# A change to a kernel

A Trainium2 kernel in raw Bass. Each change is traced through the code before it is run; then its result is given, and at the end why.

## The kernel

This version passes the check below. Parts that the changes do not touch are left out, as marked.

~~~python
from contextlib import ExitStack
import concourse.bass as bass
from concourse import mybir
ALU = mybir.AluOpType
ACT = mybir.ActivationFunctionType
X_AXIS = mybir.AxisListType.X
F32 = mybir.dt.float32
BF16 = mybir.dt.bfloat16
I32 = mybir.dt.int32
U32 = mybir.dt.uint32
U16 = mybir.dt.uint16
P = 128
HID = 64
EPS = 1e-5
GT = 8
REC = HID + 4
ROW0, ROW1, PLACE, TYPE = HID, HID + 1, HID + 2, HID + 3
PER_BANK = 512 // REC
def gnn_kernel(nc, x, src, dst, edge_attr, edge_type, W1e, b1e, W2e, b2e, W1n, b1n, W2n, b2n,
               rel_w, rel_root, rel_b, out):
    N = x.shape[0]
    E, ED = edge_attr.shape
    R = rel_w[0].shape[0]
    NB = -(-N // P)
    NP = NB * P
    LAST = N - (NB - 1) * P
    EP = 125
    EC = E // EP
# ... lines 29 to 44 stand in the diff
        def sb(name, shape, dt=F32):
            return ctx.enter_context(nc.sbuf_tensor(name, shape, dt))
        def ps(name, shape, dt=F32):
            return ctx.enter_context(nc.psum_tensor(name, shape, dt))
        def sem(name):
            return ctx.enter_context(nc.semaphore(name))
        ident = sb("ident", [P, P])
        ident_b = sb("ident_b", [P, P], BF16)
        ones = sb("ones", [P, P])
        before = sb("before", [P, P])
        iota_i = sb("iota_i", [P, P], I32)
# ... lines 56 to 66 stand in the diff
        b1e_all = sb("b1e_all", [P, HID])
        w2e = sb("w2e", [HID + 1, P])
        w1n = sb("w1n", [P, HID])
        w2n = sb("w2n", [HID, HID])
# ... lines 71 to 76 stand in the diff
        hn = sb("hn", [P, NB, HID])
        cat = sb("cat", [P, NP])
        dst_terms = sb("dst_terms", [P, BANKS, 512])
        terms_flat = dst_terms[:].rearrange("p a b -> p (a b)")
        deg = sb("deg", [P, 4, NB])
        stat = sb("stat", [P, 4, NB])
        arena1 = sb("arena1", [P, 10240])
        arena2 = sb("arena2", [P, 8 * EC + 1664])
        in_block = arena1[0:EP, 0:NB * EC // 2].bitcast(BF16).rearrange("p (k e) -> p k e", k=NB)
# ... lines 86 to 91 stand in the diff
        block_f, rank, slot_f = (edge_row(k) for k in range(4, 7))
        slot_i = edge_row(7, I32)
# ... lines 94 to 102 stand in the diff
        tiles_end = sb("tiles_end", [P, NB])
        first_slot = sb("first_slot", [P, NB])
        passed = sb("passed", [P, GT, NB - 1])
        off_f = sb("off_f", [P, GT])
        off_i = sb("off_i", [P, GT], I32)
# ... lines 108 to 128 stand in the diff
        def bank_view(t, c, a, b):
            n = len(bank_blocks(c))
            return t[:, c, 0:n * REC].rearrange("p (i w) -> p i w", w=REC)[:, :, a:b]
        pool_step = sem("pool_step")
        consts_made = sem("consts_made")
# ... lines 134 to 136 left out
        rel_in = sem("rel_in")
# ... lines 138 to 144 left out
        src_terms_out = sem("src_terms_out")
# ... lines 146 to 171 left out
        ea_turned = sem("ea_turned")
        ea_t_out = sem("ea_t_out")
        term_e_mm = sem("term_e_mm")
# ... lines 175 to 182 stand in the diff
        onehot_turned = sem("onehot_turned")
        onehot_out = sem("onehot_out")
        onehot_t_out = sem("onehot_t_out")
        terms_gathered = sem("terms_gathered")
        z_ready = sem("z_ready")
# ... lines 188 to 204 stand in the diff
            for t, a in ((dst_i, dst), (src_i, src), (type_i, edge_type)):
                sp.dma_start(t, a.rearrange("(p e) -> p e", p=EP)).then_inc(edges_in, 16)
            sp.wait_ge(zeroed, 1)
            sp.dma_start(xn[:, 0:NB - 1, :],
                         x[0:(NB - 1) * P, :].rearrange("(b p) f -> p b f", p=P)).then_inc(x_in, 16)
            sp.dma_start(xn[0:LAST, NB - 1, :], x[(NB - 1) * P:N, :]).then_inc(x_in, 16)
            attr = edge_attr.rearrange("(p e) f -> p (e f)", p=EP)
            def load_attr(g, s):
                sp.wait_ge(ea_turned, g + 1)
                sp.dma_start(ea[s][:], attr[:, bass.ds(g * P, P)]).then_inc(ea_in[s], 16)
            def store_table0(l):
                sp.wait_ge(src_terms_out, CH * (l + 1))
                sp.dma_start(table0.rearrange("(b p) f -> p b f", p=P), hn[:]).then_inc(table_stored, 16)
            store_table0(0)
            sp.wait_ge(off_ready, 1)
            sp.dma_start(offsets[0:1, :], off_i[0:NG, :]).then_inc(offsets_in, 16)
            with sp.Fori(0, EG // 2) as i:
                for s in range(2):
# ... lines 223 to 228 stand in the diff
                if l >= LAYERS:
                    k = l - LAYERS
# ... lines 231 to 242 stand in the diff
                         hn[:, 0:NB - 1, :]).then_inc(stored, 16)
            sp.dma_start(out[(NB - 1) * P:N, :], hn[0:LAST, NB - 1, :]).then_inc(stored, 16)
            sp.wait_ge(stored, 32)
        @block.gpsimd
        def _(pool):
            pool.memset(ident[:], 0.0).then_inc(pool_step, 1)
# ... lines 249 to 254 stand in the diff
            pool.affine_select(out=before[:], in_=ones[:], compare_op=ALU.is_gt, fill=0.0,
                               base=0, pattern=[[1, P]], channel_multiplier=-1).then_inc(consts_made, 1)
            pool.wait_ge(recs_blank, 16)
            with pool.Fori(0, EG // 2) as i:
                for s in range(2):
                    pool.wait_ge(rec_made, 3 * (2 * i + s) + 9)
                    pool.sem_inc(scatter_go, 1)
                    for j in range(GT):
                        pool.indirect_dma_start(
                            recs, bass.IndirectOffsetOnAxis(ap=addr_out[s][:, j:j + 1].bitcast(U32), axis=0),
                            rec_out[s][:, j, :], None).then_inc(rec_stored[s], 16)
            for l in range(2 * LAYERS):
# ... lines 267 to 281 stand in the diff
        def _(act):
            act.wait_ge(zeroed, 1)
            for i in range(GT):
                act.dma_start(we8[ED * i:ED * (i + 1), i, :], W1e[2 * HID:2 * HID + ED, :]).then_inc(weights_in, 16)
# ... lines 286 to 293 left out
            act.dma_start(b2n_c[:], b2n.rearrange("(f a) -> f a", a=1)).then_inc(weights_in, 16)
            act.dma_start(recs_by_group, no_edge[:].rearrange("p j w -> p (j w)").unsqueeze(1)
                          .to_broadcast([P, NG, GT * REC])).then_inc(recs_blank, 16)
# ... lines 297 to 302 stand in the diff
                    w = P * len(chunk(c))
                    act.wait_ge(turn_mm, CH * t + c + 1)
                    act.copy(cat[0:HID, 512 * c:512 * c + w], work[c % 2][0:HID, 0:w]).then_inc(turn_out, 1)
            def source_terms(l):
                for c in range(CH):
                    n = len(chunk(c))
                    act.wait_ge(term_mm, CH * l + c + 1)
                    act.copy(hn[:, 4 * c:4 * c + n, :],
                             work[c % 4][:, 0:P * n].rearrange("p (b w) -> p b w", b=n)[:, :, 0:HID]
                             ).then_inc(src_terms_out, 1)
            turn_state(0)
            source_terms(0)
            for q in (ea_t_out, onehot_out, onehot_t_out):
                act.sem_inc(q, 2)
            with act.Fori(0, EG // 2) as i:
                for s in range(2):
                    g = 2 * i + s
                    act.wait_ge(ea_turned, done(g))
                    act.wait_ge(term_e_mm, reusable(g))
                    act.copy(ea_t[s][:], work[s][:, 0:EP]).then_inc(ea_t_out, 1)
            for l in range(2 * LAYERS):
                if 0 < l < LAYERS:
                    source_terms(l)
                if l >= LAYERS:
                    k = l - LAYERS
# ... lines 328 to 330 left out
                                       scale=1.0 / HID).then_inc(sd_ready, 1)
                    turn_state(1 + k)
# ... lines 333 to 350 stand in the diff
                        act.wait_ge(mean_turned, CH * l + c + 1)
                        act.copy(mean_t[:, 512 * c:512 * c + w], work[c % 2][0:HID + 1, 0:w]).then_inc(mean_t_out, 1)
                    for c in range(CH):
                        w = P * len(chunk(c))
                        act.wait_ge(agg_mm, CH * l + c + 1)
                        act.copy(cat[HID:P, 512 * c:512 * c + w], work[2 + c % 2][HID:P, 0:w]).then_inc(agg_out, 1)
                    for c in range(CH):
                        w = P * len(chunk(c))
                        act.wait_ge(hidden_mm, CH * l + c + 1)
                        act.activation(hidden[:, 512 * c:512 * c + w], work[c % 2][0:HID, 0:w], ACT.Silu,
                                       bias=b1n_c[:, 0:1]).then_inc(hidden_out, 1)
            act.wait_ge(var_ready, 2)
            act.activation(stat[:, 2, :], stat[:, 1, :], ACT.Sqrt, bias=eps[:, 0:1],
# ... lines 364 to 370 stand in the diff
                    if c >= 2:
                        pe.wait_ge(turn_out, CH * t + c - 1)
                    for m, b in enumerate(chunk(c)):
                        ins = pe.transpose(work[c % 2][0:HID, m * P:(m + 1) * P], nodes[:, b, :], ident[:])
                    ins.then_inc(turn_mm, 1)
            def terms(l):
                for c in range(CH):
                    if c >= 4:
                        pe.wait_ge(src_terms_out, CH * l + c - 3)
                        pe.wait_ge(dst_terms_out, CH * l + c - 3)
                    for m, b in enumerate(chunk(c)):
                        ins = pe.matmul(work[c % 4][:, m * P:(m + 1) * P], cat[0:HID, b * P:(b + 1) * P],
                                        w_ab[:], start=True, stop=True)
                    ins.then_inc(term_mm, 1)
            turn_state(0, xn)
            pe.wait_ge(turn_out, CH)
# ... lines 387 to 389 left out
            pe.wait_ge(src_terms_out, CH)
            pe.wait_ge(dst_terms_out, CH)
# ... lines 392 to 398 stand in the diff
                    g = 2 * i + s
                    pe.wait_ge(ea_in[s], 16 * (i + 1))
                    pe.wait_ge(ea_t_out, reusable(g))
                    pe.transpose(work[s][:, 0:EP], ea[s][:], ident[0:EP, 0:EP]).then_inc(ea_turned, 1)
                    pe.wait_ge(ea_t_out, done(g))
                    pe.wait_ge(rec_made, 3 * g + 1)
                    pe.matmul(work[2 + s][0:EP, :], ea_t[s][:], we8[:].rearrange("p i f -> p (i f)"),
                              start=True, stop=True).then_inc(term_e_mm, 1)
            pe.wait_ge(offsets_in, 16)
            pe.wait_ge(consts_cast, 1)
            pe.wait_ge(rec_made, 3 * EG + 6)
            for l in range(2 * LAYERS):
                if 0 < l < LAYERS:
                    pe.wait_ge(state_ready, CH * l)
                    terms(l)
                if l < LAYERS:
                    pe.wait_ge(src_terms_out, CH * (l + 1))
                    pe.wait_ge(dst_terms_out, CH * (l + 1))
# ... lines 417 to 423 stand in the diff
                                pe.wait_ge(back_out, c - 1)
                            for m, b in enumerate(range(8 * c, min(8 * c + 8, NB))):
                                ins = pe.transpose(work[c % 2][:, m * HID:(m + 1) * HID],
                                                   cat[0:HID, b * P:(b + 1) * P], ident[0:HID, 0:HID])
                            ins.then_inc(back_mm, 1)
# ... lines 429 to 431 left out
                    turn_state(1 + k, x1 if k == 0 else hn)
                    pe.wait_ge(turn_out, CH * (2 + k))
                    for b in range(NB):
                        if b >= 4:
                            pe.wait_ge(y_out, NB * k + b - 3)
                            pe.wait_ge(root_out, NB * k + b - 3)
                        pe.matmul(work[b % 4][:, 0:(R + 1) * HID], cat[0:HID, b * P:(b + 1) * P],
# ... lines 439 to 463 stand in the diff
                    w = REC if l < LAYERS else HID
                    for j in range(GT):
                        ins = pe.matmul(sums[:, bass.ds(off[j], w)], onehot[s][:, j, :], msg[s][:, j, 0:w],
                                        start=False, stop=True, skip_group_check=True)
# ... lines 468 to 474 stand in the diff
                        if c >= 2:
                            pe.wait_ge(mean_t_out, CH * l + c - 1)
                        for m, b in enumerate(chunk(c)):
                            ins = pe.transpose(work[c % 2][0:HID + 1, m * P:(m + 1) * P], mean_n[:, b, :], ident[:])
                        ins.then_inc(mean_turned, 1)
                    for c in range(CH):
                        w = P * len(chunk(c))
                        pe.wait_ge(mean_t_out, CH * l + c + 1)
                        if c >= 2:
                            pe.wait_ge(agg_out, CH * l + c - 1)
                        pe.matmul(work[2 + c % 2][:, 0:w], w2e[:], mean_t[:, 512 * c:512 * c + w],
                                  start=True, stop=True).then_inc(agg_mm, 1)
                    for c in range(CH):
                        w = P * len(chunk(c))
                        pe.wait_ge(agg_out, CH * l + c + 1)
                        if c >= 2:
                            pe.wait_ge(hidden_out, CH * l + c - 1)
                        pe.matmul(work[c % 2][0:HID, 0:w], w1n[:], cat[:, 512 * c:512 * c + w],
                                  start=True, stop=True).then_inc(hidden_mm, 1)
                    for c in range(CH):
                        w = P * len(chunk(c))
                        pe.wait_ge(hidden_out, CH * l + c + 1)
                        if c >= 2:
                            pe.wait_ge(state_ready, CH * l + c - 1)
# ... lines 499 to 501 left out
        def _(dve):
            steps = [0]
            def step(ins):
                steps[0] += 1
                ins.then_inc(dve_step, 1)
                dve.wait_ge(dve_step, steps[0])
            for t in (xn[:, NB - 1, :], we8[:], w2e[:], no_edge[:]):
# ... lines 509 to 511 left out
            dve.memset(ones_e[:], 1.0)
            step(dve.memset(block_step[:], float(REC)))
# ... lines 514 to 523 stand in the diff
                for c in range(CH):
                    dve.wait_ge(src_terms_out, CH * l + c + 1)
                    for m, b in enumerate(chunk(c)):
                        at = REC * (b % PER_BANK)
                        ins = dve.tensor_copy(dst_terms[:, b // PER_BANK, at:at + HID],
                                              work[c % 4][:, m * P + HID:(m + 1) * P])
                    ins.then_inc(dst_terms_out, 1)
            destination_terms(0)
            dve.wait_ge(edges_in, 48)
            step(dve.tensor_scalar(part_i, dst_i, 7, None, ALU.logical_shift_right))
            step(dve.tensor_copy(block_f, part_i))
# ... lines 535 to 540 left out
            for k in range(NB):
                ins = dve.tensor_scalar(in_block[:, k, :], block_f, float(k), None, ALU.is_equal, ALU.add,
                                        accum_out=count[:, k:k + 1])
            ins.then_inc(counted, 1)
# ... lines 545 to 550 left out
            step(dve.tensor_scalar(first_slot[:], first_slot[:], float(P), -1.0, ALU.mult, ALU.add))
            step(dve.tensor_tensor(first_slot[0:EP, :], first_slot[0:EP, :], work[0][0:EP, 0:NB], ALU.add))
            assert steps[0] == RANKED
            step(dve.tensor_tensor(passed[:], tile_f[:].unsqueeze(2).to_broadcast([P, GT, NB - 1]),
                                   tiles_end[:, 0:NB - 1].unsqueeze(1).to_broadcast([P, GT, NB - 1]), ALU.is_ge))
            step(dve.tensor_tensor(passed[:], passed[:],
                                   block_step[:].unsqueeze(1).to_broadcast([P, GT, NB - 1]), ALU.mult))
            step(dve.tensor_reduce(off_f[:], passed[:], X_AXIS, ALU.add))
            dve.tensor_copy(off_i[:], off_f[:]).then_inc(off_ready, 1)
            for k in range(NB):
                step(dve.tensor_tensor_scan(rank, ones_e[0:EP, :], in_block[:, k, :], first_slot[0:EP, k:k + 1],
# ... lines 562 to 572 stand in the diff
                    dve.wait_ge(rec_stored[s], 16 * GT * i)
                dve.tensor_tensor(rec_out[s][:, :, 0:HID],
                                  work[2 + s][0:EP, :].rearrange("p (j f) -> p j f", j=GT),
                                  b1e_all[0:EP, :].unsqueeze(1).to_broadcast([EP, GT, HID]),
                                  ALU.add).then_inc(rec_made, 1)
                dve.tensor_copy(rec_out[s][:, :, HID:REC].bitcast(I32),
                                meta_i[:, bass.ds(GT * g, GT), :]).then_inc(rec_made, 1)
                dve.tensor_copy(addr_out[s][:], addr[:, bass.ds(GT * g, GT)]).then_inc(rec_made, 1)
            dve.sem_inc(rec_made, 6)
            for s in range(2):
                make_records(s, 0, s, True)
# ... lines 584 to 591 stand in the diff
                step(dve.tensor_tensor(v, v, stat[:, 0, :].unsqueeze(2).to_broadcast([P, NB, HID]), ALU.subtract))
                step(dve.tensor_tensor(res[:], v, v, ALU.mult))
                dve.tensor_reduce(stat[:, 1, :], res[:], X_AXIS, ALU.add).then_inc(var_ready, 1)
                dve.wait_ge(sd_ready, t)
                step(dve.reciprocal(stat[:, 3, :], stat[:, 2, :]))
                dve.tensor_tensor(res[:], v, stat[:, 3, :].unsqueeze(2).to_broadcast([P, NB, HID]),
                                  ALU.mult).then_inc(normed, 1)
            for l in range(2 * LAYERS):
                if 0 < l < LAYERS:
                    destination_terms(l)
                if l >= LAYERS:
                    k = l - LAYERS
                    if k == 0:
                        for c in range(-(-NB // 8)):
                            n = min(8, NB - 8 * c)
                            dve.wait_ge(back_mm, c + 1)
                            dve.tensor_tensor(v[:, 8 * c:8 * c + n, :],
                                              work[c % 2][:, 0:n * HID].rearrange("p (b f) -> p b f", b=n),
# ... lines 610 to 661 stand in the diff
                        bs = bank_blocks(c)
                        ins = dve.tensor_reduce(deg[:, 0, bs[0]:bs[-1] + 1], bank_view(sums_v, c, HID, REC),
                                                X_AXIS, ALU.add)
                    step(ins)
                    dve.tensor_scalar(mean_n[:, :, HID], deg[:, 0, :], 1.0, None, ALU.min)
                    step(dve.tensor_scalar(deg[:, 1, :], deg[:, 0, :], 1.0, None, ALU.max))
                    step(dve.reciprocal(deg[:, 2, :], deg[:, 1, :]))
                    for c in range(BANKS):
                        bs = bank_blocks(c)
                        ins = dve.tensor_tensor(mean_n[:, bs[0]:bs[-1] + 1, 0:HID], bank_view(sums_v, c, 0, HID),
                                                deg[:, 2, bs[0]:bs[-1] + 1].unsqueeze(2)
                                                .to_broadcast([P, len(bs), HID]), ALU.mult)
                        if l == LAYERS - 1:
                            ins = dve.tensor_scalar(bank_view(dst_terms, c, HID, REC), bank_view(sums_v, c, HID, REC),
                                                    1.0, None, ALU.max)
                    if l == LAYERS - 1:
                        step(ins)
                        for c in range(BANKS):
                            ins = dve.reciprocal(bank_view(dst_terms, c, HID, REC), bank_view(dst_terms, c, HID, REC))
                    ins.then_inc(mean_ready, 1)
                    for c in range(CH):
                        w = P * len(chunk(c))
                        dve.wait_ge(delta_mm, CH * l + c + 1)
                        at = cat[0:HID, 512 * c:512 * c + w]
                        dve.scalar_tensor_tensor(out=at, in0=work[2 + c % 2][0:HID, 0:w], scalar=b2n_c[:, 0:1],
                                                 in1=at, op0=ALU.add, op1=ALU.add).then_inc(state_ready, 1)
                else:
                    to = v if k == LAYERS - 1 else hn[:]
                    for c in range(BANKS):
                        bs = bank_blocks(c)
                        ins = dve.tensor_tensor(to[:, bs[0]:bs[-1] + 1, :], bank_view(sums_v, c, 0, HID),
                                                root[:, bs[0]:bs[-1] + 1, :], ALU.add)
                    step(ins)
                    if k < LAYERS - 1:
                        dve.tensor_scalar(hn[:], hn[:], 0.0, None, ALU.max).then_inc(layer_out, 1)
# ... lines 697 to 718 left out
~~~

## The check

Each version is built for the chip and then run in the instruction-level simulator with its race detector on. The run must end, and the outputs must be finite and agree with the reference within bounds. A version can fail by a data race, a semaphore race, a deadlock, NaN or inf, wrong values, a read of memory that it has not written, or a refusal by the build. The simulator fills memory that was never written with NaN and refuses most reads of bytes that still belong to an earlier tile. The race detector takes semaphore waits and drains, with what follows from them, as order. Queue order serves between TensorE's matmuls and transposes, except in the row-tile case below; on another engine it does not order a compute instruction's write after an earlier compute instruction's read, whatever the distance. It also counts as data races, when nothing orders them, two engines on one PSUM bank and 32-partition quadrant, reads included; two matmuls from different row tiles of one tiling mode into one bank and quadrant; and two Pool instructions in which different Q7 cores both read or both write the same 16 partitions, the cores being counted from each operand's start partition. A wait on an engine's compute instruction covers its earlier compute instructions. Most reads of SBUF or PSUM bytes last written under another tensor's name are refused, padding included.

## Change 1, to the kernel above

~~~diff
--- before.py
+++ after.py
@@ -29,16 +29,19 @@
     EG = EC // GT
     TILES = (E + NB * (P - 1)) // P
     NG = -(-TILES // GT)
-    PAIRS = NG // 2
+    QUADS = NG // 4
+    GP = GT - 1
     LAST_TILES = TILES - (NG - 1) * GT
     BANKS = -(-NB // PER_BANK)
     CH = -(-NB // 4)
     LAYERS = 3
-    assert EP * EC == E and EG % 2 == 0 and NG % 2 == 1 and GT * ED == P and R == 4
+    assert EP * EC == E and EG % 2 == 0 and NG % 4 == 1 and GT * ED == P and R == 4
     recs = nc.dram_tensor("recs", [NG * GT * P, REC], F32, kind="Internal").ap()
     table0 = nc.dram_tensor("table0", [NP, HID], F32, kind="Internal").ap()
     table1 = nc.dram_tensor("table1", [NP * R, HID], F32, kind="Internal").ap()
+    src_rows = nc.dram_tensor("src_rows", [NG, P], F32, kind="Internal").ap()
     recs_by_group = recs.rearrange("(g p j) w -> p g (j w)", p=P, j=GT)
+    last_tile_src = recs.rearrange("(g p j) w -> g p j w", p=P, j=GT)[:, :, GT - 1, ROW0:ROW0 + 1]
     def chunk(c):
         return range(4 * c, min(4 * c + 4, NB))
     with ExitStack() as ctx:
@@ -56,11 +59,12 @@
         iota_b = sb("iota_b", [P, P], BF16)
         iota_r = sb("iota_r", [P, R])
         tile_i = sb("tile_i", [P, GT], I32)
+        node_i = sb("node_i", [P, NB], I32)
+        node_f = sb("node_f", [P, NB])
         tile_f = sb("tile_f", [P, GT])
         block_step = sb("block_step", [P, NB - 1])
         zeros_b = sb("zeros_b", [P, 512], BF16)
         ones_e = sb("ones_e", [P, EC], BF16)
-        no_edge = sb("no_edge", [P, GT, REC])
         eps = sb("eps", [P, 1])
         we8 = sb("we8", [P, GT, HID])
         w_ab = sb("w_ab", [HID, 2 * HID])
@@ -71,6 +75,7 @@
         b1n_c = sb("b1n_c", [HID, 1])
         b2n_c = sb("b2n_c", [HID, 1])
         w_rel = [sb(f"w_rel{l}", [HID, R + 1, HID]) for l in range(LAYERS)]
+        w_twice = [sb(f"w_twice{l}", [P, R, HID]) for l in range(LAYERS)]
         b_rel = [sb(f"b_rel{l}", [P, HID]) for l in range(LAYERS)]
         xn = sb("xn", [P, NB, HID])
         x1 = sb("x1", [P, NB, HID])
@@ -86,6 +91,7 @@
         y_rows = arena1[:, 0:NB * R * HID].rearrange("p (b w) -> p b w", b=NB)
         root = arena1[:, NB * R * HID:NB * (R + 1) * HID].rearrange("p (b w) -> p b w", b=NB)
         v = arena1[:, NB * (R + 1) * HID:NB * (R + 2) * HID].rearrange("p (b w) -> p b w", b=NB)
+        weight = arena2[:, 0:NG * GT * R].rearrange("p (t r) -> p t r", r=R)
         def edge_row(k, dt=F32):
             return arena2[0:EP, k * EC:(k + 1) * EC].bitcast(dt)
         src_i, dst_i, type_i, part_i = (edge_row(k, I32) for k in range(4))
@@ -94,9 +100,14 @@
         mean_t = arena2[0:HID + 1, 0:NP]
         hidden = arena2[0:HID, NP:2 * NP]
         mean_n = arena2[:, 2 * NP:2 * NP + NB * (HID + 1)].rearrange("p (b w) -> p b w", b=NB)
-        meta = sb("meta", [EP, EC, 4])
-        meta_i = meta[:].bitcast(I32)
-        addr = sb("addr", [EP, EC], I32)
+        arena3 = sb("arena3", [P, 4 * EC])
+        meta = arena3[0:EP, :].rearrange("p (e w) -> p e w", w=4)
+        meta_i = meta.bitcast(I32)
+        src_onehot = [arena3[:, s * NB * P // 2:(s + 1) * NB * P // 2].bitcast(BF16)
+                      .rearrange("p (b e) -> p b e", b=NB) for s in range(2)]
+        arena4 = sb("arena4", [P, NB * 3 * HID // 2])
+        addr = arena4[0:EP, 0:EC].bitcast(I32)
+        src_split = arena4[:].bitcast(BF16).rearrange("p (b k f) -> p b k f", b=NB, k=3)
         count = sb("count", [EP, NB])
         tiles_i = sb("tiles_i", [P, NB], I32)
         tiles_f = sb("tiles_f", [P, NB])
@@ -108,21 +119,28 @@
         offsets = sb("offsets", [1, NG * GT], I32)
         ea = [sb(f"ea{s}", [EP, P]) for s in range(2)]
         ea_t = [sb(f"ea_t{s}", [P, EP]) for s in range(2)]
-        rec_out = [sb(f"rec_out{s}", [EP, GT, REC]) for s in range(2)]
         addr_out = [sb(f"addr_out{s}", [EP, GT], I32) for s in range(2)]
-        rec_in = [sb(f"rec_in{s}", [P, GT, REC]) for s in range(2)]
-        rows = [sb(f"rows{s}", [P, GT, HID]) for s in range(2)]
+        rec_in = [sb(f"rec_in{s}", [P, GT, REC]) for s in range(4)]
+        src_in = [sb(f"src_in{s}", [P, P], I32) for s in range(4)]
+        src_cols = sb("src_cols", [NG, P])
+        rows = [sb(f"rows{s}", [P, GP, HID]) for s in range(2)]
+        src_row = [sb(f"src_row{s}", [P, HID]) for s in range(2)]
+        src_t = [sb(f"src_t{s}", [P, 2, P]) for s in range(2)]
+        by_type = [sb(f"by_type{s}", [P, R, HID]) for s in range(2)]
         onehot_b = [sb(f"onehot_b{s}", [P, GT, P], BF16) for s in range(2)]
         onehot = [sb(f"onehot{s}", [P, GT, P]) for s in range(2)]
         onehot_t = [sb(f"onehot_t{s}", [P, GT, P]) for s in range(2)]
         z = [sb(f"z{s}", [P, GT, HID]) for s in range(2)]
         msg = [sb(f"msg{s}", [P, GT, REC]) for s in range(2)]
+        rec_out = [msg[s][0:EP, :, :] for s in range(2)]
+        no_edge = rec_in[3]
         is_type = [sb(f"is_type{s}", [P, GT, R]) for s in range(2)]
         share = [sb(f"share{s}", [P, GT]) for s in range(2)]
         sums = ps("sums", [P, BANKS * 512])
         sums_v = sums[:].rearrange("p (a b) -> p a b", a=BANKS)
         work = [ps(f"work{k}", [P, 512]) for k in range(4)]
-        turned = [work[s][:].bitcast(BF16) for s in range(2)]
+        turned = work[0][:].bitcast(BF16)
+        src_ps = work[1]
         gathered_ps = [work[2 + s] for s in range(2)]
         def bank_blocks(c):
             return range(PER_BANK * c, min(PER_BANK * c + PER_BANK, NB))
@@ -175,8 +193,15 @@
         rec_made = sem("rec_made")
         scatter_go = sem("scatter_go")
         rec_stored = [sem(f"rec_stored{s}") for s in range(2)]
-        rec_loaded = [sem(f"rec_loaded{s}") for s in range(2)]
+        rec_loaded = [sem(f"rec_loaded{s}") for s in range(4)]
         rec_used = sem("rec_used")
+        split_step = sem("split_step")
+        split_ready = sem("split_ready")
+        src_cols_in = sem("src_cols_in")
+        src_rows_stored = sem("src_rows_stored")
+        src_onehot_made = sem("src_onehot_made")
+        src_gathered = sem("src_gathered")
+        src_out = sem("src_out")
         gather_go = sem("gather_go")
         rows_in = [sem(f"rows_in{s}") for s in range(2)]
         onehot_made = sem("onehot_made")
@@ -188,17 +213,27 @@
         msg_ready = sem("msg_ready")
         summed = sem("summed")
         share_step = sem("share_step")
-        def done(n):
-            return n + 3
+        def done(n, start=2):
+            return n + 1 + start
         def reusable(n):
             return n + 1
-        USES = [PAIRS + 1, PAIRS]
-        ROWS_LAYER = [16 * (GT * PAIRS + LAST_TILES), 16 * GT * PAIRS]
+        RECS = 4
+        USES = [QUADS + 1, QUADS, QUADS, QUADS]
+        ROWS_LAYER = [16 * (GP * 2 * QUADS + LAST_TILES), 16 * GP * 2 * QUADS]
+        def rows_landed(l, i, u, nt):
+            return ROWS_LAYER[u % 2] * l + 16 * GP * (2 * i + u // 2) + 16 * nt
         def groups(eng, body):
-            with eng.Fori(0, PAIRS) as i:
-                body(i, 0, GT)
-                body(i, 1, GT)
-            body(PAIRS, 0, LAST_TILES)
+            with eng.Fori(0, QUADS) as i:
+                for u in range(4):
+                    body(i, u, GP)
+            body(QUADS, 0, LAST_TILES)
+        def staged_groups(eng, ahead, body):
+            ahead(0, 0)
+            with eng.Fori(0, QUADS) as i:
+                for u in range(4):
+                    ahead(i + (u + 1) // 4, (u + 1) % 4)
+                    body(i, u, GP)
+            body(QUADS, 0, LAST_TILES)
         block = ctx.enter_context(nc.Block())
         @block.sync
         def _(sp):
@@ -223,6 +258,10 @@
                     load_attr(2 * i + s, s)
             for s in range(2):
                 sp.wait_ge(rec_stored[s], 16 * GT * (EG // 2))
+            sp.dma_start(src_cols[:].unsqueeze(2), last_tile_src).then_inc(src_cols_in, 16)
+            sp.wait_ge(src_cols_in, 16)
+            sp.dma_start(src_rows, src_cols[:]).then_inc(src_rows_stored, 16)
+            sp.wait_ge(src_rows_stored, 16)
             for l in range(2 * LAYERS):
                 if 0 < l < LAYERS:
                     store_table0(l)
@@ -231,12 +270,14 @@
                     sp.wait_ge(y_out, NB * (k + 1))
                     sp.dma_start(table1.rearrange("(b p r) f -> p b (r f)", p=P, r=R),
                                  y_rows).then_inc(table_stored, 16)
-                def load_group(i, s, nt, l=l):
-                    n = l * NG + 2 * i + s
-                    sp.wait_ge(rec_used, reusable(n))
-                    sp.dma_start(rec_in[s][:].rearrange("p j w -> p (j w)"),
-                                 recs_by_group[:, bass.ds(2 * i + s, 1), :].rearrange("p a w -> p (a w)")
-                                 ).then_inc(rec_loaded[s], 16)
+                def load_group(i, u, nt, l=l):
+                    g = 4 * i + u
+                    sp.wait_ge(rec_used, done(l * NG + g - 4, RECS))
+                    sp.dma_start(rec_in[u][:].rearrange("p j w -> p (j w)"),
+                                 recs_by_group[:, bass.ds(g, 1), :].rearrange("p a w -> p (a w)")
+                                 ).then_inc(rec_loaded[u], 16)
+                    sp.dma_start(src_in[u][:].bitcast(F32), src_rows[bass.ds(g, 1), :].to_broadcast([P, P])
+                                 ).then_inc(rec_loaded[u], 16)
                 groups(sp, load_group)
             sp.wait_ge(normed, 2)
             sp.dma_start(out[0:(NB - 1) * P, :].rearrange("(b p) f -> p b f", p=P),
@@ -249,6 +290,7 @@
             pool.memset(ones[:], 1.0).then_inc(pool_step, 1)
             pool.iota(iota_i[:], [[1, P]], base=0, channel_multiplier=0).then_inc(consts_made, 1)
             pool.iota(tile_i[:], [[1, GT]], base=0, channel_multiplier=GT).then_inc(consts_made, 1)
+            pool.iota(node_i[:], [[P, NB]], base=0, channel_multiplier=1).then_inc(consts_made, 1)
             pool.wait_ge(pool_step, 2)
             pool.affine_select(out=ident[:], in_=ident[:], compare_op=ALU.not_equal, fill=1.0,
                                base=0, pattern=[[-1, P]], channel_multiplier=1).then_inc(consts_made, 1)
@@ -267,15 +309,16 @@
                 pool.wait_ge(table_stored, 16 * (l + 1))
                 table = table0 if l < LAYERS else table1
                 field = ROW0 if l < LAYERS else ROW1
-                def gather(i, s, nt, l=l):
-                    n = l * NG + 2 * i + s
-                    pool.wait_ge(rec_used, reusable(n))
-                    pool.wait_ge(rec_loaded[s], 16 * (l * USES[s] + i + 1))
+                def gather(i, u, nt, l=l):
+                    n = l * NG + 4 * i + u
+                    s = u % 2
+                    pool.wait_ge(rec_used, done(n - 2, RECS))
+                    pool.wait_ge(rec_loaded[u], 32 * (l * USES[u] + i + 1))
                     pool.sem_inc(gather_go, 1)
                     for j in range(nt):
                         pool.indirect_dma_start(
                             rows[s][:, j, :], None, table,
-                            bass.IndirectOffsetOnAxis(ap=rec_in[s][:, j, field:field + 1].bitcast(U32), axis=0)
+                            bass.IndirectOffsetOnAxis(ap=rec_in[u][:, j, field:field + 1].bitcast(U32), axis=0)
                         ).then_inc(rows_in[s], 16)
                 groups(pool, gather)
         @block.scalar
@@ -297,6 +340,9 @@
             for l in range(LAYERS):
                 act.dma_start(w_rel[l][:, 0:R, :], rel_w[l].rearrange("r i o -> i r o")).then_inc(rel_in, 16)
                 act.dma_start(w_rel[l][:, R, :], rel_root[l]).then_inc(rel_in, 16)
+                for h in range(2):
+                    act.dma_start(w_twice[l][HID * h:HID * (h + 1), :, :],
+                                  rel_w[l].rearrange("r i o -> i r o")).then_inc(rel_in, 16)
                 act.dma_start(b_rel[l][:], rel_b[l].partition_broadcast(P)).then_inc(rel_in, 16)
             def turn_state(t):
                 for c in range(CH):
@@ -333,18 +379,28 @@
                     for b in range(NB):
                         act.wait_ge(rel_mm, NB * k + b + 1)
                         act.copy(y_rows[:, b, :], work[b % 4][:, 0:R * HID]).then_inc(y_out, 1)
-                def edge_group(i, s, nt, l=l):
-                    n = l * NG + 2 * i + s
+                def one_hots(i, u, l=l):
+                    n = l * NG + 4 * i + u
+                    s = u % 2
                     act.wait_ge(onehot_made, done(n))
                     act.wait_ge(summed, reusable(n))
                     act.copy(onehot[s][:], onehot_b[s][:]).then_inc(onehot_out, 1)
-                    act.wait_ge(onehot_turned, done(n))
-                    act.wait_ge(terms_gathered, reusable(n))
-                    act.copy(onehot_t[s][:].rearrange("p j n -> p (j n)"), turned[s]).then_inc(onehot_t_out, 1)
+                    if l <= LAYERS:
+                        act.wait_ge(onehot_turned, done(n))
+                        act.wait_ge(terms_gathered, reusable(n))
+                        act.copy(onehot_t[s][:].rearrange("p j n -> p (j n)"), turned).then_inc(onehot_t_out, 1)
+                def messages(i, u, nt, l=l):
+                    n = l * NG + 4 * i + u
+                    s = u % 2
+                    if l >= LAYERS:
+                        act.wait_ge(src_gathered, done(n))
+                        act.wait_ge(terms_gathered, reusable(n))
+                        act.copy(src_t[s][:, 0, :], src_ps[:, 0:P])
+                        act.copy(src_t[s][0:HID, 1, :], src_ps[0:HID, P:2 * P]).then_inc(src_out, 1)
                     if l < LAYERS:
                         act.wait_ge(z_ready, done(n))
                         act.activation(msg[s][:, :, 0:HID], z[s][:], ACT.Silu).then_inc(msg_ready, 1)
-                groups(act, edge_group)
+                staged_groups(act, one_hots, messages)
                 if l < LAYERS:
                     for c in range(CH):
                         w = P * len(chunk(c))
@@ -364,7 +420,7 @@
                            scale=1.0 / HID).then_inc(sd_ready, 1)
         @block.tensor
         def _(pe):
-            pe.wait_ge(consts_made, 4)
+            pe.wait_ge(consts_made, 5)
             pe.wait_ge(x_in, 32)
             def turn_state(t, nodes):
                 for c in range(CH):
@@ -392,7 +448,7 @@
             pe.matmul(work[0][0:EP, 0:NB], before[0:EP, 0:EP], count[:], start=True, stop=True)
             pe.matmul(work[1][:, 0:NB], ones[0:EP, :], count[:], start=True, stop=True).then_inc(count_mm, 1)
             pe.wait_ge(dve_step, RANKED)
-            for q in (ea_turned, term_e_mm, onehot_turned, terms_gathered, summed):
+            for q in (ea_turned, term_e_mm, onehot_turned, src_gathered, terms_gathered, summed):
                 pe.sem_inc(q, 2)
             with pe.Fori(0, EG // 2) as i:
                 for s in range(2):
@@ -417,7 +473,7 @@
                 if l >= LAYERS:
                     k = l - LAYERS
                     if k == 0:
-                        pe.wait_ge(rel_in, 16 * 3 * LAYERS)
+                        pe.wait_ge(rel_in, 16 * 5 * LAYERS)
                         pe.wait_ge(state_ready, CH * LAYERS)
                         for c in range(-(-NB // 8)):
                             if c >= 2:
@@ -439,25 +495,55 @@
                                   w_rel[k][:].rearrange("i r o -> i (r o)"), start=True, stop=True).then_inc(rel_mm, 1)
                     pe.wait_ge(y_out, NB * (k + 1))
                     pe.wait_ge(root_out, NB * (k + 1))
+                pe.wait_ge(split_ready, l + 1)
                 for a in range(BANKS):
                     pe.matmul(sums_v[:, a, :], zeros_b[:, 0:P], zeros_b[:], start=True, stop=True)
-                def edge_group(i, s, nt, l=l):
-                    g = 2 * i + s
+                def turn_one_hots(i, u, l=l):
+                    n = l * NG + 4 * i + u
+                    s = u % 2
+                    if l > LAYERS:
+                        return
+                    pe.wait_ge(onehot_made, done(n))
+                    pe.wait_ge(onehot_t_out, done(n - 1))
+                    for j in range(GT):
+                        ins = pe.transpose(turned[:, j * P:(j + 1) * P], onehot_b[s][:, j, :], ident_b[:])
+                    ins.then_inc(onehot_turned, 1)
+                def gather_and_sum(i, u, nt, l=l):
+                    g = 4 * i + u
                     n = l * NG + g
-                    regs = [pe.alloc_register(f"off{l}_{s}_{nt}_{j}") for j in range(GT)]
+                    s = u % 2
+                    pe.wait_ge(src_onehot_made, done(n))
+                    pe.wait_ge(src_out, done(n - 1))
+                    if l < LAYERS:
+                        for b in range(NB):
+                            ins = pe.matmul(src_ps[:, 0:3 * HID], src_onehot[s][:, b, :],
+                                            src_split[:, b, :, :].rearrange("p k f -> p (k f)"),
+                                            start=(b == 0), stop=(b == NB - 1))
+                    else:
+                        for b in range(NB):
+                            pe.matmul(src_ps[:, 0:P], src_split[:, b, 0:2, :].rearrange("p k f -> p (k f)"),
+                                      src_onehot[s][:, b, :], start=(b == 0), stop=(b == NB - 1))
+                        for b in range(NB):
+                            ins = pe.matmul(src_ps[0:HID, P:2 * P], src_split[:, b, 2, :],
+                                            src_onehot[s][:, b, :], start=(b == 0), stop=(b == NB - 1))
+                    ins.then_inc(src_gathered, 1)
+                    regs = [pe.alloc_register(f"off{l}_{u}_{nt}_{j}") for j in range(GT)]
                     pe.load(regs, offsets[0:1, bass.ds(GT * g, GT)])
                     off = [pe.snap(r, min_val=0, max_val=512 * (BANKS - 1) + REC * (PER_BANK - 1)) for r in regs]
-                    pe.wait_ge(onehot_made, done(n))
-                    pe.wait_ge(onehot_t_out, reusable(n))
-                    for j in range(GT):
-                        ins = pe.transpose(turned[s][:, j * P:(j + 1) * P], onehot_b[s][:, j, :], ident_b[:])
-                    ins.then_inc(onehot_turned, 1)
-                    pe.wait_ge(onehot_t_out, done(n))
                     pe.wait_ge(z_ready, reusable(n))
-                    a, w = (0, HID) if l < LAYERS else (HID, R)
-                    for j in range(GT):
-                        ins = pe.matmul(gathered_ps[s][:, j * w:(j + 1) * w], onehot_t[s][:, j, :],
-                                        terms_flat[:, bass.ds(off[j] + a, w)], start=True, stop=True)
+                    if l <= LAYERS:
+                        pe.wait_ge(onehot_t_out, done(n))
+                        a, w = (0, HID) if l < LAYERS else (HID, R)
+                        for j in range(GT):
+                            ins = pe.matmul(gathered_ps[s][:, j * w:(j + 1) * w], onehot_t[s][:, j, :],
+                                            terms_flat[:, bass.ds(off[j] + a, w)], start=True, stop=True)
+                    if l >= LAYERS:
+                        k = l - LAYERS
+                        pe.wait_ge(src_out, done(n))
+                        pe.matmul(gathered_ps[s][:, R * HID:2 * R * HID], src_t[s][:, 0, :],
+                                  w_twice[k][:].rearrange("i r o -> i (r o)"), start=True, stop=False)
+                        ins = pe.matmul(gathered_ps[s][:, R * HID:2 * R * HID], src_t[s][0:HID, 1, :],
+                                        w_rel[k][:, 0:R, :].rearrange("i r o -> i (r o)"), start=False, stop=True)
                     ins.then_inc(terms_gathered, 1)
                     pe.wait_ge(onehot_out, done(n))
                     pe.wait_ge(msg_ready, done(n))
@@ -468,7 +554,7 @@
                     ins.then_inc(summed, 1)
                     for r in regs:
                         pe.free_register(r)
-                groups(pe, edge_group)
+                staged_groups(pe, turn_one_hots, gather_and_sum)
                 if l < LAYERS:
                     pe.wait_ge(mean_ready, l + 1)
                     for c in range(CH):
@@ -514,10 +600,11 @@
             for b in range(PER_BANK - 1, NB - 1, PER_BANK):
                 dve.memset(block_step[:, b:b + 1], float(512 - REC * (PER_BANK - 1)))
             dve.memset(no_edge[:, :, PLACE:TYPE + 1], -1.0).then_inc(zeroed, 1)
-            dve.wait_ge(consts_made, 4)
+            dve.wait_ge(consts_made, 5)
             dve.tensor_copy(iota_b[:], iota_i[:])
             dve.tensor_copy(iota_r[:], iota_i[:, 0:R])
             dve.tensor_copy(tile_f[:], tile_i[:])
+            dve.tensor_copy(node_f[:], node_i[:])
             dve.tensor_copy(ident_b[:], ident[:]).then_inc(consts_cast, 1)
             dve.wait_ge(consts_cast, 1)
             def destination_terms(l):
@@ -562,11 +649,11 @@
                                             ALU.mult, ALU.add))
                 step(dve.copy_predicated(slot_f, in_block[:, k, :].bitcast(U16), rank))
             step(dve.tensor_copy(slot_i, slot_f))
-            step(dve.tensor_scalar(addr[:], slot_i, ((1 << 21) - 1) & ~(GT * P - 1), None, ALU.bitwise_and))
+            step(dve.tensor_scalar(addr, slot_i, ((1 << 21) - 1) & ~(GT * P - 1), None, ALU.bitwise_and))
             step(dve.tensor_scalar(part_i, slot_i, P - 1, 3, ALU.bitwise_and, ALU.logical_shift_left))
-            step(dve.tensor_tensor(addr[:], addr[:], part_i, ALU.bitwise_or))
+            step(dve.tensor_tensor(addr, addr, part_i, ALU.bitwise_or))
             step(dve.tensor_scalar(part_i, slot_i, 7, GT - 1, ALU.logical_shift_right, ALU.bitwise_and))
-            step(dve.tensor_tensor(addr[:], addr[:], part_i, ALU.bitwise_or))
+            step(dve.tensor_tensor(addr, addr, part_i, ALU.bitwise_or))
             def make_records(g, i, s, first):
                 dve.wait_ge(term_e_mm, done(g))
                 if not first:
@@ -584,8 +671,15 @@
             with dve.Fori(1, EG // 2) as i:
                 for s in range(2):
                     make_records(2 * i + s, i, s, False)
-            for q in (rec_used, onehot_made, z_ready, msg_ready):
+            for q in (onehot_made, src_onehot_made, src_out, z_ready, msg_ready):
                 dve.sem_inc(q, 2)
+            dve.sem_inc(rec_used, RECS)
+            def split(nodes):
+                step(dve.tensor_copy(src_split[:, :, 0, :], nodes))
+                step(dve.tensor_tensor(v, nodes, src_split[:, :, 0, :], ALU.subtract))
+                step(dve.tensor_copy(src_split[:, :, 1, :], v))
+                step(dve.tensor_tensor(v, v, src_split[:, :, 1, :], ALU.subtract))
+                dve.tensor_copy(src_split[:, :, 2, :], v).then_inc(split_ready, 1)
             def norm(t, res):
                 step(dve.tensor_reduce(stat[:, 0, :], v, X_AXIS, ALU.add))
                 step(dve.tensor_scalar(stat[:, 0, :], stat[:, 0, :], 1.0 / HID, None, ALU.mult))
@@ -610,52 +704,83 @@
                                               xn[:, 8 * c:8 * c + n, :], ALU.add).then_inc(back_out, 1)
                         dve.wait_ge(back_out, -(-NB // 8))
                         norm(1, x1)
-                        dve.wait_ge(rel_in, 16 * 3 * LAYERS)
+                        dve.wait_ge(rel_in, 16 * 5 * LAYERS)
                     for b in range(NB):
                         dve.wait_ge(y_out, NB * k + b + 1)
                         dve.tensor_tensor(root[:, b, :], work[b % 4][:, R * HID:(R + 1) * HID], b_rel[k][:],
                                           ALU.add).then_inc(root_out, 1)
-                def edge_group(i, s, nt, l=l):
-                    n = l * NG + 2 * i + s
-                    rec = rec_in[s]
-                    dve.wait_ge(rec_loaded[s], 16 * (l * USES[s] + i + 1))
-                    dve.wait_ge(onehot_turned, reusable(n))
+                dve.wait_ge(src_terms_out, CH * min(l + 1, LAYERS))
+                split(hn[:] if l != LAYERS else x1[:])
+                def one_hots(i, u, l=l):
+                    n = l * NG + 4 * i + u
+                    s = u % 2
+                    rec = rec_in[u]
+                    dve.wait_ge(rec_loaded[u], 32 * (l * USES[u] + i + 1))
+                    if l <= LAYERS:
+                        dve.wait_ge(onehot_turned, reusable(n))
                     dve.wait_ge(onehot_out, reusable(n))
                     for j in range(GT):
                         ins = dve.tensor_scalar(onehot_b[s][:, j, :], iota_b[:], rec[:, j, PLACE:PLACE + 1], None,
                                                 ALU.is_equal)
                     ins.then_inc(onehot_made, 1)
+                    dve.wait_ge(src_gathered, reusable(n))
+                    dve.tensor_tensor(src_onehot[s], src_in[u][:].unsqueeze(1).to_broadcast([P, NB, P]),
+                                      node_f[:].unsqueeze(2).to_broadcast([P, NB, P]),
+                                      ALU.is_equal).then_inc(src_onehot_made, 1)
+                def messages(i, u, nt, l=l):
+                    n = l * NG + 4 * i + u
+                    s = u % 2
+                    rec = rec_in[u]
                     types = rec[:, :, TYPE:TYPE + 1].to_broadcast([P, GT, R])
                     type_row = iota_r[:].unsqueeze(1).to_broadcast([P, GT, R])
                     dve.wait_ge(summed, reusable(n))
                     if l < LAYERS:
                         dve.tensor_tensor(msg[s][:, :, HID:REC], type_row, types, ALU.is_equal)
-                        dve.wait_ge(rows_in[s], ROWS_LAYER[s] * l + 16 * GT * i + 16 * nt)
+                        dve.wait_ge(src_gathered, done(n))
+                        dve.tensor_reduce(src_row[s][:], src_ps[:, 0:3 * HID].rearrange("p (k f) -> p f k", k=3),
+                                          X_AXIS, ALU.add).then_inc(src_out, 1)
+                        dve.wait_ge(rows_in[s], rows_landed(l, i, u, nt))
                         dve.wait_ge(msg_ready, reusable(n))
-                        dve.tensor_tensor(z[s][:], rows[s][:], rec[:, :, 0:HID], ALU.add).then_inc(rec_used, 1)
+                        dve.tensor_tensor(z[s][:, 0:GP, :], rows[s][:], rec[:, 0:GP, 0:HID], ALU.add)
+                        dve.wait_ge(src_out, done(n))
+                        dve.tensor_tensor(z[s][:, GP, :], src_row[s][:], rec[:, GP, 0:HID],
+                                          ALU.add).then_inc(rec_used, 1)
                         dve.wait_ge(terms_gathered, done(n))
-                        dve.wait_ge(rec_used, done(n))
+                        dve.wait_ge(rec_used, done(n, RECS))
                         dve.tensor_tensor(z[s][:], z[s][:], gathered_ps[s][:].rearrange("p (j f) -> p j f", j=GT),
                                           ALU.add).then_inc(z_ready, 1)
                     else:
-                        m = n - LAYERS * NG
-                        dve.tensor_tensor(is_type[s][:], type_row, types, ALU.is_equal).then_inc(share_step, 1)
-                        dve.wait_ge(share_step, 3 * m + 1)
-                        dve.wait_ge(terms_gathered, done(n))
-                        dve.tensor_tensor(is_type[s][:], is_type[s][:],
-                                          gathered_ps[s][:, 0:GT * R].rearrange("p (j r) -> p j r", j=GT),
-                                          ALU.mult).then_inc(share_step, 1)
-                        dve.wait_ge(share_step, 3 * m + 2)
-                        dve.tensor_reduce(share[s][:], is_type[s][:], X_AXIS, ALU.add).then_inc(share_step, 1)
-                        dve.wait_ge(share_step, 3 * m + 3)
-                        dve.sem_inc(z_ready, 1)
-                        dve.wait_ge(rows_in[s], ROWS_LAYER[s] * l + 16 * GT * i + 16 * nt)
-                        dve.tensor_tensor(msg[s][:, :, 0:HID], rows[s][:],
-                                          share[s][:].unsqueeze(2).to_broadcast([P, GT, HID]),
+                        k = l - LAYERS
+                        m = 4 * (n - LAYERS * NG)
+                        slots = weight[:, bass.ds(GT * (n - l * NG), GT), :]
+                        last = weight[:, bass.ds(GT * (n - l * NG) + GP, 1), :].rearrange("p a r -> p (a r)")
+                        if k == 0:
+                            dve.tensor_tensor(is_type[s][:], type_row, types, ALU.is_equal).then_inc(share_step, 1)
+                            dve.wait_ge(share_step, m + 1)
+                            dve.wait_ge(terms_gathered, done(n))
+                            dve.tensor_tensor(slots, is_type[s][:],
+                                              gathered_ps[s][:, 0:GT * R].rearrange("p (j r) -> p j r", j=GT),
+                                              ALU.mult).then_inc(share_step, 1)
+                        else:
+                            dve.wait_ge(terms_gathered, done(n))
+                            dve.sem_inc(share_step, 2)
+                        dve.wait_ge(share_step, m + 2)
+                        dve.tensor_tensor(by_type[s][:],
+                                          gathered_ps[s][:, R * HID:2 * R * HID].rearrange("p (r f) -> p r f", r=R),
+                                          last.unsqueeze(2).to_broadcast([P, R, HID]),
+                                          ALU.mult).then_inc(z_ready, 1)
+                        dve.tensor_reduce(share[s][:], slots, X_AXIS, ALU.add).then_inc(share_step, 1)
+                        dve.wait_ge(z_ready, done(n))
+                        dve.tensor_reduce(msg[s][:, GP, 0:HID], by_type[s][:].rearrange("p r f -> p f r"),
+                                          X_AXIS, ALU.add).then_inc(share_step, 1)
+                        dve.wait_ge(share_step, m + 3)
+                        dve.wait_ge(rows_in[s], rows_landed(l, i, u, nt))
+                        dve.tensor_tensor(msg[s][:, 0:GP, 0:HID], rows[s][:],
+                                          share[s][:, 0:GP].unsqueeze(2).to_broadcast([P, GP, HID]),
                                           ALU.mult).then_inc(msg_ready, 1)
                         dve.wait_ge(msg_ready, done(n))
                         dve.sem_inc(rec_used, 1)
-                groups(dve, edge_group)
+                staged_groups(dve, one_hots, messages)
                 dve.wait_ge(summed, done(l * NG + NG - 1))
                 if l < LAYERS:
                     for c in range(BANKS):
~~~

### Trace

1. Hunks in order.
- Constants: `PAIRS` becomes `QUADS = NG // 4`, `GP = 7`; assert `NG % 4 == 1`; DRAM `src_rows`; view `last_tile_src`.
- SBUF: `node_i`, `node_f`, `w_twice`, `weight` over `arena2`, `arena3` (meta / `src_onehot`), `arena4` (addr / `src_split`), four `rec_in`, `src_in`, `src_cols`, `src_row`, `src_t`, `by_type`; `rec_out` becomes a view of `msg`, `no_edge` becomes `rec_in[3]`.
- PSUM: `turned` is `work[0]` only, `src_ps = work[1]`.
- Semaphores: four `rec_loaded`, split/src semaphores, `done(n, start)`.
- Queues: sp builds `src_rows` and loads two DMAs per group; pool adds an iota and gathers 7 tiles; act, pe, dve are staged.

2. SBUF space. New per-partition sizes: `w_twice` 3×1024, `rec_in` two more ×2176, `src_in` 4×512, `src_t` 2×1024, `by_type` 2×1024, `src_row` 512; removed `no_edge` 2176, `rec_out` 4352, and rows shrink by 512. NB and EC depend on input shapes that are not printed, so the total cannot be formed. `arena4` is NB·384 bytes and must hold EC words, also unseen.

3. Aliases `rec_out` = `msg`, `no_edge` = `rec_in[3]`. The last reads of `rec_out` are the scatters. sp waits `rec_stored[s]` in full before its `src_cols` load and the group loads. DVE's first `msg` write is `dve.tensor_tensor(msg[s][:, :, HID:REC], ...)`, after `rec_loaded[u]` in `one_hots`, hence after sp's waits. `no_edge` is read by act's `recs_blank` DMA; pool waits `recs_blank` 16 before scattering, so sp's load of `rec_in[3]` follows. Names are one tensor in both cases, and `zeroed` precedes the read. Closed.

4. `src_rows`: does group g's column layout match? `last_tile_src[g, p]` is slot `(g p j)` at j=7, field ROW0. `src_cols` has NG partitions and needs NG ≤ 128, which a matching `off_i[0:NG, :]` already requires. Its field holds an integer src written as I32 through `rec_out[..].bitcast(I32)`. The copy is bit-exact, F32 to F32. `src_in[u]` is I32 and the DMA destination is its F32 bitcast. Both sizes are 4 bytes and no cast occurs. The row broadcast gives every partition the src of edge e.
DVE compares I32 `src_in` with F32 `node_f[p,b] = 128b+p` and writes BF16. The engine converts integers to fp32, exact here. Empty slots carry ROW0 of the blank record: memset leaves `no_edge` zero, so integer 0, node 0; PLACE is -1, so the one-hot drops them. Closed.
Is ROW0 the source node itself? `table0` is stored as `(b p) f` and gathered with ROW0 as row index, so ROW0 = src. ROW1 indexes `(b p r)`, src·R+type. Consistent.

5. Last group: `QUADS` quads plus one style. `LAST_TILES = TILES-(NG-1)·8` may be 1 to 8. `body(QUADS, 0, LAST_TILES)` calls gather with nt = LAST_TILES into `rows[s][:, j, :]`, j < nt, where `rows` has only GP = 7. An 8 would overrun; the value depends on E. With fewer than 7, the remaining rows hold older gathers, finite, and PLACE -1 discards them. In the last group tile 7 comes through the one-hot with src 0. `USES` and `ROWS_LAYER = 16(7·2·QUADS + LAST)` for slot 0: two uses per quad plus the last; `rows_landed` at i=QUADS, u=0 gives 16·7·2·QUADS + 16·LAST. At u=2, i=0: 16·7 + 16·7. Closed, LAST_TILES ≤ 7 being unseen.

6. `rec_loaded[u]` gets 32 per use, waits `32(l·USES[u]+i+1)`. Two DMAs share it, but the next pair on u waits `rec_used` ≥ done(n-4, 4) = n+1. Increments start at 4, and group m's release makes 4+m+1, so n+1 means group n-4 released (n-4+5 = n+1). For n=0..3: values 1..4 hold after `sem_inc(rec_used, RECS)`. Pool `done(n-2,4)` = n+3: group n-2 released; rows slot free. Closed.
Is `rec_in` fully read at release? In layers < 3, z GP add reads rec and is on DVE after others. `src_in` was read earlier in DVE order, and the wait on an instruction covers its earlier ones. Pool's index reads are complete since `rows_in` was awaited before. In late layers, `sem_inc(rec_used)` follows the wait on `msg_ready` done(n), covering earlier DVE work including `one_hots(n)`. But `one_hots(n+1)` reads another u. Closed.

7. Staging for deadlock. DVE order: oh(0), oh(1), msg(0), oh(2), msg(1)... `one_hots(n+1)` waits `onehot_turned` reusable(n+1) = n+2, start 2, so turned n-1; `onehot_out` n+2, meaning n-1 done; `src_gathered` reusable: n-1 gathered. PE order: turn(0), turn(1), gs(0), turn(2)... turn(n+1) waits `onehot_t_out` done(n) = n+3: act has copied n. `onehot_t_out` begins at 2 from act. Act: oh(0), oh(1), m(0). Act oh(n+1) waits `summed` n+2, i.e. n-1 summed, from gs(n-1), which precedes turn(n+1) on PE. It then waits turned(n+1) and `terms_gathered` n-1. gs(n-1) waits `msg_ready` of n-1, by act m(n-1), before oh(n+1). No cycle: DVE msg(n-1) precedes oh(n+1).

8. PE gs(n): `src_onehot_made` n, `src_out` done(n-1), then matmuls, `z_ready` reusable(n) (the `z_ready` of n-2). `gathered_ps[s]` reuse is correct: z_ready in late layers is incremented at the by_type multiply, after slots read. Fine.
In l = LAYERS, `terms_gathered` increments once, at the last `ins`; `src_out` done(n) awaits act m(n), which waits `src_gathered`. Act m(n) comes after act oh(n+1), which needs turned(n+1), made by PE turn(n+1) before gs(n). It also needs DVE oh(n+1), before DVE msg(n). Closed.

9. Semaphores skipped in layers > 3. `onehot_turned` and `onehot_t_out` stop after l=3 and are not used later. `gs` waits `onehot_t_out` only for l ≤ 3. Closed. At l = 3, `turn(0)` waits done(n-1), fine. Layer changes: `turned` sits in `work[0]`, written by PE; its predecessor act reads at layer start. `turn(0)` follows the `split_ready` wait and matmuls behind `y_out`/`root_out` waits. For l > 3, `work[1]` likewise.

10. PSUM accumulation. Late `src_ps`: first group to columns 0:128 on all partitions, start at b=0, ends; second to columns 128:256, partitions 0:64, start clears bits of that bank in quadrants 0-1, with no later accumulation to the first. `gathered_ps`: one-hot weights write columns 0:32 with start=True; then columns 256:512, start then accumulate. Columns sequential, safe. Column count 3·64 = 192, 4·64 = 256: within a bank.
Row tiles: `src_t[0:HID,1]` has K = 64 at row 0, against K = 128 before into the same bank. These are accumulation of differing heights, both from row 0. The check counts only different row tiles of one tiling mode as a race; K=64 at partition 0 and K=128 at 0 are different modes. The check speaks of "one tiling mode", so this closes.

11. Act late `messages`: two copies from `src_ps`, then `src_out` once; PE waits cover both. DVE in layers < 3 increments `src_out`, act in layers ≥ 3. Do increments from two engines mix? `src_out` for n = 3NG by act needs `src_gathered` by PE, which needs earlier `src_out`. Ordered. `src_t[s]` overwrite waits `terms_gathered` n-2. Closed.
Dtypes: `src_split` BF16 × BF16 one-hot, fp32 PSUM; `src_t` F32 × `w_twice` F32. `src_t[:,0]` holds parts 0 on rows 0-63 and 1 on 64-127, doubled weights sum them; part 2 with `w_rel`. Three bf16 parts hold 24 bits. Values match.

12. `split` nodes. Layers l<3: `hn[:]` holds source terms, awaited with `src_terms_out` CH(l+1). At l = 3, x1 after `norm`; for l > 3, `hn`, the layer output. But is x1 complete? `norm(1, x1)` ends with `.then_inc(normed, 1)`, and `dve.wait_ge(rel_in, ...)` follows in print. Does DVE order it before `split(x1)`? Root adds wait `y_out`, which needs PE, whose `turn_state(1+k, x1)` must wait on normed (lines 429-431 left out). y_out follows turn_out follows PE's x1 read. The chain orders it. For l>3, likewise through `layer_out`.
`v` in `split`: scratch at l<3 is `arena1`, whose `in_block` bytes share the same tensor; in_block reads ended earlier, and DVE `step`s order them. `v` at l=3 was read by norm, ordered by the same chain. At l = 5, `to = v` follows split: v is read by the last copy, and `split_ready` chains through PE to summed. `src_split` rewrites wait for `summed` of the layer before, which covers its gathers. In the first layer `split` overwrites `arena4` while `addr` was read by DVE `make_records`, and no `step` covers those copies.

13. That last point: is the final `addr_out` copy ordered before `split(hn)` at l=0? `dve.tensor_copy(addr_out[s][:], addr[...]).then_inc(rec_made, 1)` is DVE, and `split` first writes `src_split` over `addr`. Between stand `sem_inc`s and `dve.wait_ge(src_terms_out, CH * min(l + 1, LAYERS))`; at l=0 that wants CH, already met by act's `source_terms(0)` before the edge loop and already awaited in `destination_terms(0)`. It says nothing of the last `make_records`. The check states that queue order on a non-TensorE engine does not order a write after an earlier read, whatever the distance. `dst_terms_out` was earlier too.
The overlap: `addr` is `arena4[0:EP, 0:EC]`, its last group's columns GT(EG-1) onward; `src_split[:, :, 0, :]` covers bytes 384b to 384b+127 of each partition. The last 8 words at byte 4(EC-8) might fall in the gap 128..383; then the first write misses it. The second write, part 1, comes after a `step` wait on `dve_step` incremented by the first copy; a wait on an instruction covers its earlier ones, so it is ordered. The first copy therefore races only where addr's unawaited bytes meet part 0.

14. Which reads are unawaited? Inside `make_records`, `dve.wait_ge(term_e_mm, done(g))` waits PE, and PE's matmul of g waits `rec_made` ≥ 3g+1. With `sem_inc(rec_made, 6)`, that equals group g-2's first increment (6+3(g-2)+1 = 3g+1), i.e. its record add. So the final waits cover addr reads up to EG-4 by the add of EG-3. Further, `rec_stored[s] ≥ 16·GT·i` at the last i (EG/2-1) covers scatters of groups EG-4 and EG-3, so pool's `rec_made` waits cover their copies. Groups EG-2 and EG-1 stay open: 16 words, bytes 4(EC-16) to 4EC, a 64-byte run. Whether it meets part 0 depends on EC modulo 96: part 0 occupies words 96b to 96b+31. The shapes are not printed.

15. `v` at l=0 is unaffected. `arena3`: `src_onehot` over `meta`, written after `rec_loaded`, which follows every scatter. Closed. `weight` over `arena2` at l=3: last `mean_t`/`hidden` readers are PE, and `delta_mm` orders them; `mean_n` likewise. Also bounded by arena2 size: NG·32 words against 8EC+1664, with NG·8 ≈ EC plus padding; closes roughly.

16. Other DVE adjacencies. `share_step` at k=0: m+1, m+2, then by_type's `z_ready`, share gives m+3, msg GP gives m+4. Waiting `share_step` ≥ m+3 covers share. Next group's m+4 base matches. `sem_inc(share_step, 2)` at k>0 makes m+2: the prior group's increments have finished by then, since DVE has waited `msg_ready` done(n-1) on a later instruction, which covers them. `msg[:, GP]` finishes before `msg_ready` on the later instruction, covered. `z[:, GP]` waits `src_out`, and `rec_used` done covers both z adds. `split`'s unstepped last copy reads v; v's next writer follows later chains. `src_row` rewrite waits `src_gathered` n; PE's gs(n) waits z_ready n-2 covering the read. Closed.

17. Weighing. Pipeline counts, bank use and arithmetic close. One hazard stays: `split` writing part 0 over `addr` with no wait after the last two record groups' `addr` reads. The race depends on unseen EC: 64 of 384 bytes shift, so it meets part 0 for 47 of 96 residues, provided the run lies within the NB parts. For 125·EC = E with EG even, EC is a multiple of 16, so the 16-word run is aligned and starts at EC-16 modulo 96: residues 0 and 16 hit part 0, four others miss. The riskiest access is therefore that copy, closed in four of six residues; the forecast is a pass, with a data race the first alternative.

Verdict before the run: it passes the check (chance of passing: 60 in 100).

### Result

The version was refused by the build.

~~~text
ValueError: Your last dimension for recs ap.ap=[[544, 12928]] isn't contiguous! This results in O(n) DMAs for 1 element each. Fix or silence with `dma_start(..., allow_slow_non_contiguous=True)` or `with nc.allow_non_contiguous_dma(reason=...)`, which add [1, 1] padding
  line 841, in kernel: gnn_kernel(nc, *args[:13], args[13:16], args[16:19], args[19:22], out)
  line 238, in gnn_kernel: @block.sync
  line 261, in _: sp.dma_start(src_cols[:].unsqueeze(2), last_tile_src).then_inc(src_cols_in, 16)
~~~

## Trying a fix

The build refuses the `src_cols` load. Its source `last_tile_src` takes the one word `ROW0:ROW0 + 1` out of every eighth record, so after merging the access is 12928 = NG * 128 single words (NG = 101), 544 = GT * REC words apart, with no contiguous last dimension. The change's `last_tile_src` line set it off. This repair reads a contiguous run per record and compacts it on chip, since storing a picked column by DMA would repeat the slip on the SBUF side. Reading the four fields `HID:REC` gives a unit step. DVE then picks ROW0 into `src_cols`, and the later store and broadcast stay contiguous. The four fields of 128 records fill exactly one partition row of `z[0]`, unused until the layers, so no SBUF is added. No other printed DMA of the change has such a last dimension.

~~~diff
--- before.py
+++ after.py
@@ -42,5 +42,5 @@
     src_rows = nc.dram_tensor("src_rows", [NG, P], F32, kind="Internal").ap()
     recs_by_group = recs.rearrange("(g p j) w -> p g (j w)", p=P, j=GT)
-    last_tile_src = recs.rearrange("(g p j) w -> g p j w", p=P, j=GT)[:, :, GT - 1, ROW0:ROW0 + 1]
+    last_tile_src = recs.rearrange("(g p j) w -> g p j w", p=P, j=GT)[:, :, GT - 1, HID:REC]
     def chunk(c):
         return range(4 * c, min(4 * c + 4, NB))
@@ -135,4 +135,5 @@
         rec_out = [msg[s][0:EP, :, :] for s in range(2)]
         no_edge = rec_in[3]
+        src_fields = z[0][0:NG, :, :].rearrange("p j (q w) -> p (j q) w", w=REC - HID)
         is_type = [sb(f"is_type{s}", [P, GT, R]) for s in range(2)]
         share = [sb(f"share{s}", [P, GT]) for s in range(2)]
@@ -199,4 +200,5 @@
         split_ready = sem("split_ready")
         src_cols_in = sem("src_cols_in")
+        src_cols_made = sem("src_cols_made")
         src_rows_stored = sem("src_rows_stored")
         src_onehot_made = sem("src_onehot_made")
@@ -259,6 +261,6 @@
             for s in range(2):
                 sp.wait_ge(rec_stored[s], 16 * GT * (EG // 2))
-            sp.dma_start(src_cols[:].unsqueeze(2), last_tile_src).then_inc(src_cols_in, 16)
-            sp.wait_ge(src_cols_in, 16)
+            sp.dma_start(src_fields, last_tile_src).then_inc(src_cols_in, 16)
+            sp.wait_ge(src_cols_made, 1)
             sp.dma_start(src_rows, src_cols[:]).then_inc(src_rows_stored, 16)
             sp.wait_ge(src_rows_stored, 16)
@@ -675,4 +677,6 @@
                 dve.sem_inc(q, 2)
             dve.sem_inc(rec_used, RECS)
+            dve.wait_ge(src_cols_in, 16)
+            dve.tensor_copy(src_cols[:].bitcast(I32), src_fields.bitcast(I32)[:, :, 0]).then_inc(src_cols_made, 1)
             def split(nodes):
                 step(dve.tensor_copy(src_split[:, :, 0, :], nodes))
~~~

Every run of the load is now four contiguous words. SP waits for DVE's copy before storing, and the group loads follow, so the first write of `z[0]` is ordered after its read. The new DVE wait on `src_cols_in` also follows every scatter, which orders `split` after the last `addr` reads and closes the race left open in step 17. Node numbers copy exactly. Remaining risks are the unseen SBUF total, a bitcast of the view, and a fault the refusal hid. Chance of passing: 66 in 100.

The patched version passed the check.

The pass confirms that the refused load was the fault. The patch cures it: the source now has a unit-step last dimension, and DVE compacts the field. It also adds an order: DVE waits for SP's load, and so for all scatters, before the first `split`. By the code this wait closes the race of step 17, but no run showed that race or tested the wait alone. The patched version was not run on a chip.

## Why change 1 failed

The rule that decides is the builder's, shown by its message: in raw Bass a DMA's DRAM side may not skip elements along its last real dimension unless the call or a surrounding `nc.allow_non_contiguous_dma` allows it, and there a trailing dimension of size 1 does not help. The Trainium skill's DMA page says such an access lowers to one descriptor per element and advises rearranging it. Before the change, `load_group` moved whole records by DMA, and the source field was picked from `rec_in` in SBUF.

On a chip. The build refuses this version, so no program exists and nothing reaches a chip.

The trace in hindsight. Step 4 went wrong. It followed `last_tile_src` for values and dtypes ("The copy is bit-exact, F32 to F32") and closed, without asking what the DMA's last dimension steps by. REC and GT are printed, so the step could be computed, and the DMA page's row on a strided last dimension marks the pattern as one to examine.

Steps 12 to 14 named a second hazard: `split` writes `src_split` over `addr` with nothing ordering it after the last two record groups' reads. Step 17 then forecast a pass although that hazard was left open for two of six alignments of EC. In the patched version DVE waits on `src_cols_in`. SP issues that load only after waiting for every scatter, and each scatter follows its group's `addr_out` copy, so all `addr` reads come before `split`. Whether the race would have been reported is not known, since the build stopped first.

Step 16 gives a wrong reason for the rewrite of `src_row`. In `gather_and_sum` the increment of `src_gathered` comes before `pe.wait_ge(z_ready, reusable(n))`, so that wait does not stand between the old read and the rewrite. The order holds all the same: in `messages` of group n-2, DVE waits on `rec_used`, which the add that reads `src_row` increments.

To carry over. When a change adds a DMA that picks one field from each record, work out the step of its last dimension larger than 1 and check whether the call permits a non-contiguous access; correct values and dtypes do not get it past the builder.
